# A change to a kernel

A Trainium2 kernel in Tile. Each change is traced through the code before it is run; then its result is given, and at the end why.

## The inputs

From the reference program:

~~~python
kernel_name = 'mk_gnn_resnorm_d1_gnn_r8_120e50'
_drawn_inputs = setup_inputs
def setup_inputs(seed: int=0):
    np.random.seed(seed)
    _w = jnp.asarray
    def _rec_inputs():
        import jax
        import jax.numpy as jnp
        _gk = jax.random.key(seed)
        x = -0.000202 + 1 * jax.random.normal(jax.random.fold_in(_gk, 1), (6250, 128), jnp.float32)
        src = jax.random.randint(jax.random.fold_in(_gk, 2), (100000,), 0, 6250, jnp.int32)
        dst = jnp.minimum((6250 * jax.random.uniform(jax.random.fold_in(_gk, 3), (100000,)) ** 2.0).astype(jnp.int32), 49999)
        _o = jnp.argsort(dst, stable=True)
        src = src[_o]
        dst = dst[_o]
        edge_attr_128 = -8.16379e-05 + 0.999858 * jax.random.normal(jax.random.fold_in(_gk, 12), (100000, 128), jnp.float32)
        return (x, src, dst, edge_attr_128)
    x, src, dst, edge_attr_128 = _rec_inputs()
    def _L0_gnn_setup():
        import jax, jax.numpy as jnp
        import numpy as np
        N, E, D = (6250, 100000, 128)
        SLOPE = 0.2
        key = jax.random.key(seed)
        ks = jax.random.split(key, 8)
        x = jax.random.normal(ks[0], (N, D), dtype=jnp.float32)
        alpha = jax.random.normal(ks[1], (E, D), dtype=jnp.float32)
        Wl = jax.random.normal(ks[2], (D, D), dtype=jnp.float32) / np.sqrt(D).astype(np.float32)
        bl = jax.random.normal(ks[3], (D,), dtype=jnp.float32) * 0.01
        Wr = jax.random.normal(ks[4], (D, D), dtype=jnp.float32) / np.sqrt(D).astype(np.float32)
        br = jax.random.normal(ks[5], (D,), dtype=jnp.float32) * 0.01
        src = jax.random.randint(ks[6], (E,), 0, N, dtype=jnp.int64)
        dst = jax.random.randint(ks[7], (E,), 0, N, dtype=jnp.int64)
        return {'x': x, 'alpha': alpha, 'Wl': Wl, 'bl': bl, 'Wr': Wr, 'br': br, 'src': src, 'dst': dst}
    _L0_gnn_all = _L0_gnn_setup()
    _L0_gnn_in = {k: v for k, v in _L0_gnn_all.items() if k in ('Wl', 'bl', 'Wr', 'br')}
    del _L0_gnn_all
    return {'x': x, 'src': src, 'dst': dst, 'edge_attr_128': edge_attr_128, 'L0_gnn_Wl': _L0_gnn_in['Wl'], 'L0_gnn_bl': _L0_gnn_in['bl'], 'L0_gnn_Wr': _L0_gnn_in['Wr'], 'L0_gnn_br': _L0_gnn_in['br']}
def setup_inputs(seed=0):
    import zlib
    import numpy as np
    out = dict(_drawn_inputs(seed))
    spreads = {}
    factors = {'L0_gnn_bl': 8.0, 'L0_gnn_br': 8.0}
    for name, (base, spread) in spreads.items():
        noise = np.random.default_rng([zlib.crc32(name.encode()), seed]).standard_normal(out[name].shape)
        drawn = base * np.exp(spread * noise) if base else spread * noise
        out[name] = jnp.asarray(drawn.astype(out[name].dtype))
    for name, factor in factors.items():
        out[name] = (out[name] * factor).astype(out[name].dtype)
    return out
~~~

## The kernel

This version passes the check below.

~~~python
from contextlib import ExitStack
import numpy as np
import concourse.bacc as bacc
import concourse.bass as bass
import concourse.tile as tile
from concourse import mybir
from concourse.bass_utils import run_bass_kernel_spmd
F32 = mybir.dt.float32
BF16 = mybir.dt.bfloat16
I32 = mybir.dt.int32
AF = mybir.ActivationFunctionType
OP = mybir.AluOpType
AX = mybir.AxisListType
ET = mybir.EngineType
D = 128
GE = 768
JT = GE // 128
HJ = 3
WIN = 112
AHEAD = 10
LOADS = 3
BMAX = 8
GX = 10
DECAY = 40.0
SCAT = 7
SL = WIN + 1
SLOPE = 0.2
EPS = 1e-5
TINY = 1e-30
DMIN = 1e-20
def groups_of(E):
    out, e, t = [], 0, 0
    while True:
        n = min(GE, E - e)
        J = -(-n // 128)
        out.append((e, -(-n // J), J, t))
        t += J
        if e + n >= E:
            return out, t
        e += GE - 1
def divisor(n, cap=128):
    return max(d for d in range(1, cap + 1) if n % d == 0)
def batches_of(G):
    body = G - SCAT
    tail = [2, 4]
    while tail and sum(tail) > body:
        tail.pop()
    body -= sum(tail)
    sizes = [BMAX] * (body // BMAX)
    if body % BMAX:
        sizes.append(body % BMAX)
    return sizes + tail[::-1] + [SCAT - 2, 2]
def gnn_kernel(tc, x, xT, srcT, drow, dA, dB, gmeta, gcol, alpha, WlrT, bl, br, ident, iota, dseq, sseq, out):
    nc = tc.nc
    NPAD, E = x.shape[0], dA.shape[0] * dA.shape[1]
    N = out.shape[0] - WIN
    GR, T = groups_of(E)
    G = len(GR)
    NB = NPAD // 128
    Pc, Cc = dA.shape
    with ExitStack() as top:
        const = top.enter_context(tc.tile_pool(name="const", bufs=1))
        dram = top.enter_context(tc.tile_pool(name="dram", bufs=1, space=bass.MemoryType.DRAM))
        hr = dram.tile([NPAD, 3 * D], BF16, name="hr")
        idt = const.tile([128, 128], F32, name="idt")
        hlx = dram.tile([NPAD, 2 * D], F32, name="hlx")
        rel = dram.tile([G, GE], BF16, name="rel")
        wlr = const.tile([128, 2 * D], F32, name="wlr")
        wl = wlr[:, :D]
        ones = const.tile([128, 1], F32, name="ones")
        flag = const.tile([1, 1], I32, name="flag")
        with ExitStack() as ctx:
            gx = ctx.enter_context(tc.tile_pool(name="gx", bufs=AHEAD + 2))
            ld = ctx.enter_context(tc.tile_pool(name="ld", bufs=LOADS + 1))
            wk = ctx.enter_context(tc.tile_pool(name="wk", bufs=2))
            ps = ctx.enter_context(tc.tile_pool(name="ps", bufs=1, space=bass.MemoryType.PSUM))
            ctx.enter_context(tc.manual_schedule())
            src_sb = const.tile([128, T], I32, name="src_sb")
            TX = GR[min(AHEAD, GX, G) - 1][3] + GR[min(AHEAD, GX, G) - 1][2]
            src_x = const.tile([128, TX], I32, name="src_x")
            nc.sync.dma_start(src_x, srcT[:, :TX])
            XG, AL, DR, HW, XW = {}, {}, {}, {}, {}
            OHT, OH, XT, S, R, SUM, DT, NT, CP, SC, HS, TM = ({} for _ in range(12))
            def gather(g):
                e0, npg, J, t0 = GR[g]
                XG[g] = gx.tile([128, JT, 2 * D], F32, name="xg")
                for j in range(J):
                    o, i = (XG[g][:npg, j, D:], x) if g < GX else (XG[g][:npg, j, :], hlx)
                    ix = src_x if t0 + j < TX else src_sb
                    nc.gpsimd.indirect_dma_start(
                        out=o, out_offset=None, in_=i,
                        in_offset=bass.IndirectOffsetOnAxis(ap=ix[:npg, t0 + j:t0 + j + 1], axis=0))
            for g in range(min(AHEAD, GX, G)):
                gather(g)
            nc.sync.dma_start(src_sb, srcT)
            gc = const.tile([128, -(-G // 128)], F32, name="gc")
            gci = const.tile([128, -(-G // 128)], I32, name="gci")
            nc.scalar.dma_start(gci, gcol)
            nc.vector.tensor_copy(gc, gci)
            nc.vector.memset(gc[0:1, 0:1], 0.0)
            for i in range(0, G, 128):
                n = min(128, G - i)
                di = wk.tile([128, GE], I32, name="di", bufs=1)
                nc.scalar.dma_start(di[:n], drow[i:i + n, :])
                do = wk.tile([128, GE], BF16, name="do", bufs=1)
                nc.vector.tensor_scalar(do[:n], di[:n], gc[:n, i // 128:i // 128 + 1], None, op0=OP.subtract)
                nc.scalar.dma_start(rel[i:i + n, :], do[:n])
            met = const.tile([128, 2, G], I32, name="met")
            nc.scalar.dma_start(met, bass.AP(tensor=gmeta.tensor, offset=gmeta.offset,
                                             ap=[[0, 128], [G, 2], [1, G]]))
            iop = const.tile([128, 1], F32, name="iop")
            nc.scalar.dma_start(iop, iota)
            nc.sync.dma_start(wlr, WlrT)
            bb = const.tile([128, 2, D], F32, name="bb")
            for i, b in enumerate((bl, br)):
                nc.scalar.dma_start(bb[:, i, :], bass.AP(tensor=b.tensor, offset=b.offset, ap=[[0, 128], [1, D]]))
            nc.scalar.dma_start(idt, ident)
            first, last = met[:, 0, :], met[:, 1, :]
            wf = const.tile([128, G], F32, name="wf")
            nc.vector.tensor_copy(wf, first)
            nc.vector.memset(wf[:, 0:1], 0.0)
            wi = const.tile([1, G], I32, name="wi")
            nc.vector.tensor_copy(wi, wf[0:1, :])
            scal = const.tile([128, G], F32, name="scal")
            nc.vector.tensor_copy(scal, iop.to_broadcast([128, G]))
            nc.vector.tensor_tensor(scal[0:1, :], last[0:1, :], wf[0:1, :], op=OP.subtract)
            nc.vector.memset(ones, 1.0)
            tiny = const.tile([128, 1], F32, name="tiny")
            nc.vector.memset(tiny, TINY)
            epsc = const.tile([128, 1], F32, name="epsc")
            nc.vector.memset(epsc, EPS)
            low = const.tile([SL, G], F32, name="low")
            bsum = const.tile([128, D], F32, name="bsum")
            nc.vector.tensor_add(bsum, bb[:, 0, :], bb[:, 1, :])
            idb = const.tile([128, 128], BF16, name="idb")
            nc.vector.tensor_copy(idb, idt)
            HWB, XWB = [], []
            for i in range(LOADS + 1):
                HWB.append(const.tile([SL, 3, D], BF16, name=f"hw{i}"))
                nc.vector.memset(HWB[i][0:1], 0.0)
            for i in range(LOADS + 5):
                XWB.append(const.tile([SL, D], F32, name=f"xw{i}"))
                nc.vector.memset(XWB[i][0:1], 0.0)
            CB = 4
            chunks = [(b, min(CB, NB - b)) for b in range(0, NB, CB)]
            xts, hb, hl, hh = {}, {}, {}, {}
            def table_load(i):
                b, k = chunks[i]
                xts[i] = wk.tile([128, CB * 128], F32, name="xts", tag="r", bufs=3)
                nc.sync.dma_start(xts[i][:, :k * 128], xT[:, b * 128:(b + k) * 128])
            def rows(i):
                b, k = chunks[i]
                return slice(b * 128, (b + k) * 128)
            for i in range(min(2, len(chunks))):
                table_load(i)
            for i in range(len(chunks) + 4):
                if i + 2 < len(chunks):
                    table_load(i + 2)
                if i < len(chunks):
                    b, k = chunks[i]
                    p = ps.tile([128, CB, D], F32, name="hs", bufs=2)
                    q = ps.tile([128, CB, D], F32, name="xtp", bufs=2)
                    for j in range(k):
                        nc.tensor.matmul(p[:, j], xts[i][:, j * 128:(j + 1) * 128], wlr[:, D:], start=True, stop=True)
                    for j in range(k):
                        nc.tensor.matmul(q[:, j], xts[i][:, j * 128:(j + 1) * 128], wl, start=True, stop=True)
                    hb[i] = wk.tile([128, CB, D], F32, name="hb", bufs=6)
                    nc.vector.tensor_tensor(hb[i][:, :k], p[:, :k], bsum[:, None, :].to_broadcast([128, k, D]),
                                            op=OP.add)
                n = len(chunks)
                if 0 <= i - 2 < n:
                    j, k = i - 2, chunks[i - 2][1]
                    nc.vector.tensor_tensor(hb[j][:, :k], hb[j][:, :k], hh[j][:, :k, 0, :], op=OP.subtract)
                if 0 <= i - 4 < n:
                    j, k = i - 4, chunks[i - 4][1]
                    nc.vector.tensor_tensor(hh[j][:, :k, 2, :], hb[j][:, :k], hh[j][:, :k, 1, :], op=OP.subtract)
                    nc.scalar.dma_start(hr[rows(j), :].rearrange("(k p) d -> p k d", p=128),
                                        hh[j][:, :k].rearrange("p k t d -> p k (t d)"))
                if 0 <= i - 1 < n:
                    j, k = i - 1, chunks[i - 1][1]
                    hh[j] = wk.tile([128, CB, 3, D], BF16, name="hh", tag="oh", bufs=5)
                    nc.scalar.activation(hh[j][:, :k, 0, :], hb[j][:, :k], AF.Copy)
                if 0 <= i - 3 < n:
                    j, k = i - 3, chunks[i - 3][1]
                    nc.scalar.activation(hh[j][:, :k, 1, :], hb[j][:, :k], AF.Copy)
                if i < n:
                    k = chunks[i][1]
                    hl[i] = wk.tile([128, CB, D], F32, name="hl", bufs=3)
                    nc.scalar.activation(hl[i][:, :k], q[:, :k], AF.Copy)
                    nc.sync.dma_start(hlx[rows(i), :D].rearrange("(k p) d -> p k d", p=128), hl[i][:, :k])
                    nc.sync.dma_start(hlx[rows(i), D:], x[rows(i), :])
            for g in range(GX, min(AHEAD, G)):
                gather(g)
            def loads(g):
                e0, npg, J, t0 = GR[g]
                AL[g] = ld.tile([128, JT, D], F32, name="al")
                nc.sync.dma_start(AL[g][:npg, :J, :], bass.AP(
                    tensor=alpha.tensor, offset=alpha.offset + e0 * D, ap=[[J * D, npg], [D, J], [1, D]]))
                DR[g] = ld.tile([128, GE], BF16, name="dr")
                nc.sync.dma_start(DR[g], bass.AP(tensor=rel.tensor, offset=rel.offset + g * GE, ap=[[0, 128], [1, GE]]))
            def win(g):
                return nc.values_load(wi[0:1, g:g + 1], engines=[ET.SP], min_val=0, max_val=N - 1,
                                      skip_runtime_bounds_check_because="dst holds node numbers")
            def windows(g):
                w = win(g)
                HW[g] = HWB[g % len(HWB)]
                nc.sync.dma_start(HW[g][1:SL].rearrange("p k d -> p (k d)"), hr[bass.ds(w, WIN), :])
                XW[g] = XWB[g % len(XWB)]
                nc.sync.dma_start(XW[g][1:SL], x[bass.ds(w, WIN), :])
            def halves(g):
                e0, npg, J, t0 = GR[g]
                return [(h, j0, min(HJ, J - j0)) for h, j0 in enumerate(range(0, J, HJ))]
            def onehot_rows(g):
                e0, npg, J, t0 = GR[g]
                OHT[g] = wk.tile([SL, GE], BF16, name="oht", bufs=3)
                n = npg * J
                nc.vector.tensor_scalar(OHT[g][:, :n], DR[g][:SL, :n], scal[:SL, g:g + 1], None, op0=OP.is_equal)
            def transposes(g):
                e0, npg, J, t0 = GR[g]
                OH[g] = wk.tile([128, JT, SL], F32, name="oh", tag="oh", bufs=5)
                if g < GX:
                    XT[g] = wk.tile([128, JT, 128], F32, name="xt", tag="xt")
                    for h, j0, k in halves(g):
                        p = ps.tile([128, HJ, 128], F32, name="xtp", bufs=2)
                        for j in range(k):
                            nc.tensor.transpose(p[:, j, :npg], XG[g][:npg, j0 + j, D:], idt[:npg, :npg])
                        nc.scalar.activation(XT[g][:, j0:j0 + k, :npg], p[:, :k, :npg], AF.Copy)
                q = ps.tile([128, JT, SL + 1], BF16, name="ohp")
                for j in range(J):
                    nc.tensor.transpose(q[:npg, j, :SL], OHT[g][:, j * npg:(j + 1) * npg], idb[:SL, :SL])
                nc.scalar.activation(OH[g][:npg, :J], q[:npg, :J, :SL], AF.Copy)
            def scores(g):
                e0, npg, J, t0 = GR[g]
                S[g] = wk.tile([128, JT, D], F32, name="s")
                for h, j0, k in halves(g):
                    p = ps.tile([128, HJ, D], F32, name="hs", bufs=2)
                    HS[g, h] = p
                    if g >= GX:
                        nc.tensor.matmul(p[:npg, :k, :], idt[:npg, :npg], XG[g][:npg, j0:j0 + k, :D],
                                         start=True, stop=False)
                    for j in range(k):
                        o = (j0 + j) * npg
                        if g < GX:
                            nc.tensor.matmul(p[:npg, j, :], XT[g][:, j0 + j, :npg], wl, start=True, stop=False)
                        for i in range(3):
                            nc.tensor.matmul(p[:npg, j, :], OHT[g][:, o:o + npg], HW[g][:, i, :],
                                             start=False, stop=(i == 2 and (g < GX or j == k - 1)))
            def times_alpha(g, h):
                e0, npg, J, t0 = GR[g]
                if h >= len(halves(g)):
                    return
                _, j0, k = halves(g)[h]
                m = wk.tile([128, 1], F32, name="m", bufs=4)
                nc.vector.tensor_tensor_reduce(
                    S[g][:npg, j0:j0 + k].rearrange("p j d -> p (j d)"),
                    HS[g, h][:npg, :k].rearrange("p j d -> p (j d)"),
                    AL[g][:npg, j0:j0 + k].rearrange("p j d -> p (j d)"),
                    scale=1.0, scalar=0.0 if h == 0 else TM[g][:npg], op0=OP.mult, op1=OP.max, accum_out=m[:npg])
                TM[g] = m
            def lrelu(g):
                e0, npg, J, t0 = GR[g]
                s = S[g][:npg, :J].rearrange("p j d -> p (j d)")
                nc.vector.scalar_tensor_tensor(s, s, SLOPE, s, op0=OP.mult, op1=OP.max)
            def group_max(g):
                e0, npg, J, t0 = GR[g]
                m = TM[g]
                TM[g] = ps.tile([128, 128], F32, name="tm")
                nc.tensor.transpose(TM[g][:, :npg], m[:npg].to_broadcast([npg, 128]), idt[:npg, :npg])
            TL = {}
            def shift0(g):
                npg = GR[g][1]
                TL[g] = wk.tile([128, 1], F32, name="tl")
                nc.vector.tensor_reduce(TL[g], TM[g][:, :npg], axis=AX.X, op=OP.max)
            def shift1(g):
                NT[g] = wk.tile([128, 1], F32, name="nt", bufs=3)
                if g == 0:
                    nc.vector.tensor_scalar(NT[g], TL[g], -1.0, None, op0=OP.mult)
                else:
                    nc.vector.tensor_scalar(NT[g], TL[g], CP[g], -1.0, op0=OP.max, op1=OP.mult)
            def shift2(g):
                if g + 1 < G:
                    CP[g + 1] = wk.tile([128, 1], F32, name="cp", bufs=3)
                    nc.vector.tensor_scalar(CP[g + 1], NT[g], -1.0, -DECAY, op0=OP.mult, op1=OP.add)
            def exps(g):
                e0, npg, J, t0 = GR[g]
                R[g] = wk.tile([128, JT, 2 * D], F32, name="r", tag="r", bufs=3)
                nc.scalar.activation(R[g][:npg, :J, :D], S[g][:npg, :J], AF.Exp, bias=NT[g][:npg], scale=1.0)
                if g > 0:
                    SC[g] = wk.tile([1, 1], F32, name="sc")
                    nc.scalar.activation(SC[g], NT[g - 1][0:1], AF.Exp, bias=NT[g][0:1], scale=-1.0)
            def weighted(g):
                e0, npg, J, t0 = GR[g]
                nc.vector.tensor_mul(R[g][:npg, :J, D:], R[g][:npg, :J, :D], XG[g][:npg, :J, D:])
            def sums(g, part):
                e0, npg, J, t0 = GR[g]
                js = list(range(J - 1, -1, -1))
                if part == 0:
                    SUM[g] = ps.tile([SL, 2 * D], F32, name="sum", bufs=2)
                for j in js[:J // 2] if part == 0 else js[J // 2:]:
                    nc.tensor.matmul(SUM[g], OH[g][:npg, j, :], R[g][:npg, j, :], start=(j == J - 1), stop=(j == 0))
            def carry(g):
                if g + 1 < G:
                    nc.scalar.activation(R[g + 1][0:1, 0, :], SUM[g][0:1, :], AF.Copy, scale=SC[g + 1])
                DT[g] = wk.tile([SL, D], F32, name="dt")
                nc.scalar.activation(DT[g], SUM[g][:, :D], AF.Identity, bias=tiny[:SL], scale=1.0)
                z = wk.tile([SL, D], F32, name="z", bufs=1)
                nc.scalar.activation(z, SUM[g][:, :D], AF.Relu, bias=ones[:SL], scale=-1.0 / DMIN, accum_out=low[:, g:g + 1])
            BT = {}
            bsz = batches_of(G)
            g0 = 0
            for bi, k in enumerate(bsz):
                for i in range(k):
                    BT[g0 + i] = (bi, i, k)
                g0 += k
            YB, MV, VV, RS, RD, ST = ({} for _ in range(6))
            def combine0(g):
                RD[g] = wk.tile([SL, D], F32, name="rd")
                nc.vector.reciprocal(RD[g], DT[g])
            def combine1(g):
                nc.vector.tensor_mul(RD[g], SUM[g][:, D:], RD[g])
            def combine2(g):
                bi, i, k = BT[g]
                if i == 0:
                    YB[bi] = wk.tile([SL, BMAX, D], F32, name="yb", bufs=4)
                    MV[bi] = wk.tile([SL, BMAX, 2], F32, name="mv", bufs=4)
                nc.vector.tensor_add(YB[bi][:, i, :], RD[g], XW[g])
            def combine3(g):
                bi, i, k = BT[g]
                ST[g] = wk.tile([SL, 6], F32, name="st")
                nc.vector.bn_stats(ST[g], YB[bi][:, i, :])
            def combine4(g):
                bi, i, k = BT[g]
                nc.vector.bn_aggr(MV[bi][:, i, :], ST[g])
            def rstd0(bi):
                k = bsz[bi]
                VV[bi] = wk.tile([SL, BMAX], F32, name="vv")
                nc.scalar.activation(VV[bi][:, :k], MV[bi][:, :k, 1], AF.Sqrt, bias=epsc[:SL], scale=1.0)
            def rstd1(bi):
                k = bsz[bi]
                RS[bi] = wk.tile([SL, 2, BMAX], F32, name="rs", bufs=4)
                nc.vector.reciprocal(RS[bi][:, 0, :k], VV[bi][:, :k])
                nc.vector.scalar_tensor_tensor(RS[bi][:, 1, :k], MV[bi][:, :k, 0], -1.0, RS[bi][:, 0, :k],
                                               op0=OP.mult, op1=OP.mult)
            def finish(g):
                bi, i, k = BT[g]
                o = wk.tile([SL, D], F32, name="o", bufs=6)
                nc.scalar.activation(o, YB[bi][:, i, :], AF.Identity, bias=RS[bi][:, 1, i:i + 1],
                                     scale=RS[bi][:, 0, i:i + 1])
                w = win(g)
                nc.sync.dma_start(out[bass.ds(w, WIN), :], o[1:SL])
            scat = []
            def finish_rows(g):
                bi, i, k = BT[g]
                o = wk.tile([SL, D], F32, name="o", bufs=6)
                nc.scalar.activation(o, YB[bi][:, i, :], AF.Identity, bias=RS[bi][:, 1, i:i + 1],
                                     scale=RS[bi][:, 0, i:i + 1])
                st = nc.gpsimd.indirect_dma_start(
                    out=out, out_offset=bass.IndirectOffsetOnAxis(ap=ridx[:, g - G + SCAT:g - G + SCAT + 1], axis=0),
                    in_=o, in_offset=None, bounds_check=N + WIN - 1, oob_is_err=False)
                for p in scat:
                    tc.declare_no_dep(st.ins, p.ins, reason="the rows of different groups")
                scat.append(st)
            ridx = const.tile([SL, SCAT], I32, name="ridx")
            def row_indices():
                g0 = G - SCAT
                node = wk.tile([SL, SCAT], F32, name="node", bufs=1)
                past = wk.tile([SL, SCAT], F32, name="past", bufs=1)
                nc.vector.tensor_scalar(node, wf[:SL, g0:], iop[:SL], None, op0=OP.add)
                nc.vector.tensor_tensor(past[:, :SCAT - 1], wf[:SL, g0 + 1:], wf[:SL, g0:G - 1], op=OP.subtract)
                nc.vector.memset(past[:, SCAT - 1:], float(WIN))
                nc.vector.tensor_scalar(past, past, iop[:SL], float(4 * (N + WIN)), op0=OP.is_le, op1=OP.mult)
                nc.vector.memset(past[0:1], float(4 * (N + WIN)))
                nc.vector.tensor_tensor(ridx, node, past, op=OP.add)
            pending, todo0, todo1 = [], [], []
            for g in range(min(LOADS, G)):
                loads(g)
                windows(g)
            onehot_rows(0)
            chk = const.tile([128, 8], F32, name="chk")
            def checks():
                nc.vector.memset(chk, 0.0)
                da = wk.tile([Pc, Cc], I32, name="da", tag="xt")
                db = wk.tile([Pc, Cc], I32, name="db", tag="xt")
                nc.sync.dma_start(da, dA)
                nc.sync.dma_start(db, dB)
                junk = wk.tile([128, max(Cc, G)], F32, name="junk", bufs=1)
                nc.vector.scalar_tensor_tensor(junk[:Pc, :Cc], da, 1.0, db, op0=OP.mult,
                                               op1=OP.not_equal, accum_out=chk[:Pc, 0:1])
                nc.vector.scalar_tensor_tensor(junk[:Pc, :Cc], da, 1.0, db, op0=OP.mult,
                                               op1=OP.is_gt, accum_out=chk[:Pc, 1:2])
                nc.vector.scalar_tensor_tensor(junk[:1, :G], last[:1], -float(WIN - 1), wf[:1], op0=OP.add,
                                               op1=OP.is_gt, accum_out=chk[:1, 2:3])
                nc.vector.tensor_scalar(chk[:1, 3:4], wf[:1, G - 1:G], float(N - WIN), None, op0=OP.is_lt)
            def combine(g):
                for f in (combine0, combine1, combine2, combine3, combine4):
                    f(g)
            def flush(n):
                for _ in range(n):
                    if pending:
                        finish(pending.pop(0))
            for t in range(G):
                a, c, d, e = t - 1, t - 2, t - 3, t - 4
                A, C, DD, EE = 0 <= a, 0 <= c, 0 <= d, 0 <= e
                if EE:
                    carry(e)
                flush(1 if t < G - 24 else 2)
                if A:
                    scores(a)
                    times_alpha(a, 0)
                if t + 1 < G:
                    onehot_rows(t + 1)
                if A:
                    times_alpha(a, 1)
                transposes(t)
                if DD:
                    sums(d, 0)
                if A:
                    group_max(a)
                if DD:
                    sums(d, 1)
                if C:
                    weighted(c)
                if EE:
                    combine0(e)
                if A:
                    lrelu(a)
                if EE:
                    combine1(e)
                if A:
                    shift0(a)
                if EE:
                    combine2(e)
                if A:
                    shift1(a)
                    exps(a)
                if EE:
                    combine3(e)
                if A:
                    shift2(a)
                for bi in todo1:
                    rstd1(bi)
                    g1 = sum(bsz[:bi + 1])
                    pending += range(g1 - bsz[bi], g1)
                for bi in todo0:
                    rstd0(bi)
                todo1, todo0 = todo0, []
                if EE:
                    combine4(e)
                    if BT[e][1] == BT[e][2] - 1:
                        todo0.append(BT[e][0])
                if t == G // 2:
                    checks()
                    row_indices()
                if t + AHEAD < G:
                    gather(t + AHEAD)
                if t + LOADS < G:
                    loads(t + LOADS)
                    windows(t + LOADS)
            z = G - 1
            nb = len(bsz)
            carry(z - 3)
            for bi in todo1:
                rstd1(bi)
                g1 = sum(bsz[:bi + 1])
                pending += range(g1 - bsz[bi], g1)
            assert not todo0
            sums(z - 2, 0)
            sums(z - 2, 1)
            combine(z - 3)
            weighted(z - 1)
            scores(z)
            times_alpha(z, 0)
            times_alpha(z, 1)
            carry(z - 2)
            sums(z - 1, 0)
            group_max(z)
            sums(z - 1, 1)
            lrelu(z)
            shift0(z)
            shift1(z)
            exps(z)
            flush(G)
            combine(z - 2)
            rstd0(nb - 2)
            weighted(z)
            carry(z - 1)
            sums(z, 0)
            sums(z, 1)
            rstd1(nb - 2)
            combine(z - 1)
            for g in range(G - SCAT, z - 1):
                finish_rows(g)
            carry(z)
            combine(z)
            rstd0(nb - 1)
            rstd1(nb - 1)
            finish_rows(z - 1)
            finish_rows(z)
            good = wk.tile([SL, G], F32, name="good", bufs=1)
            nc.vector.tensor_scalar(good, low, 0.0, None, op0=OP.is_le)
            nc.vector.memset(good[0:1], 0.0)
            nc.vector.tensor_reduce(chk[:SL, 6:7], good, axis=AX.X, op=OP.add)
            pt = ps.tile([1, 8], F32, name="tm")
            nc.tensor.matmul(pt, ones, chk, start=True, stop=True)
            fl = const.tile([1, 8], F32, name="fl")
            nc.vector.tensor_copy(fl, pt)
            df = const.tile([1, 4], F32, name="df")
            nc.vector.tensor_scalar(df[:, 0:1], fl[:, 0:1], float(G), None, op0=OP.add)
            nc.vector.tensor_tensor(df[:, 1:2], df[:, 0:1], fl[:, 6:7], op=OP.not_equal)
            nc.vector.tensor_reduce(df[:, 2:3], fl[:, 1:4], axis=AX.X, op=OP.add)
            nc.vector.tensor_tensor(flag, df[:, 1:2], df[:, 2:3], op=OP.add)
        bad = nc.values_load(flag[0:1, 0:1], min_val=0, max_val=1 << 20, skip_runtime_bounds_check_because="only compared with zero")
        with tc.If(bad > 0):
            general_path(tc, x, alpha, dseq, sseq, hr, idt, wl, out)
def general_path(tc, x, alpha, dseq, sseq, hr, idt, wl, out):
    nc = tc.nc
    N, E = out.shape[0] - WIN, dseq.shape[0] * dseq.shape[1]
    P = dseq.shape[1]
    C = dseq.shape[0]
    NPAD = -(-N // 128) * 128
    with ExitStack() as ctx:
        tb = ctx.enter_context(tc.tile_pool(name="tb", bufs=1))
        wk = ctx.enter_context(tc.tile_pool(name="gwk", bufs=1))
        ps = ctx.enter_context(tc.tile_pool(name="gps", bufs=1, space=bass.MemoryType.PSUM))
        MX = tb.tile([128, NPAD], F32, name="MX")
        DN = tb.tile([128, NPAD, 2], F32, name="DN")
        nc.vector.memset(MX, -3.0e38)
        nc.vector.memset(DN, 0.0)
        def scores(i):
            ii = wk.tile([P, 2], I32, name="ii")
            nc.sync.dma_start(ii[:, 0:1], sseq[bass.ds(i, 1), :].rearrange("a p -> p a"))
            nc.sync.dma_start(ii[:, 1:2], dseq[bass.ds(i, 1), :].rearrange("a p -> p a"))
            dr = wk.tile([1, P], I32, name="gdr")
            nc.sync.dma_start(dr, dseq[bass.ds(i, 1), :])
            al = wk.tile([P, D], F32, name="gal")
            nc.sync.dma_start(al, alpha[bass.ds(i * P, P), :])
            xg = wk.tile([P, D], F32, name="gxg")
            nc.gpsimd.indirect_dma_start(out=xg, out_offset=None, in_=x,
                                         in_offset=bass.IndirectOffsetOnAxis(ap=ii[:, 0:1], axis=0))
            hg = wk.tile([P, 3, D], BF16, name="ghg")
            nc.gpsimd.indirect_dma_start(out=hg.rearrange("p k d -> p (k d)"), out_offset=None, in_=hr,
                                         in_offset=bass.IndirectOffsetOnAxis(ap=ii[:, 1:2], axis=0))
            p = ps.tile([128, P], F32, name="gp")
            nc.tensor.transpose(p, xg, idt[:P, :P])
            xt = wk.tile([128, P], F32, name="gxt")
            nc.vector.tensor_copy(xt, p)
            q = ps.tile([P, D], F32, name="gq")
            nc.tensor.matmul(q, xt, wl, start=True, stop=True)
            s = wk.tile([P, D], F32, name="gs")
            nc.vector.tensor_add(s, hg[:, 0, :], hg[:, 1, :])
            nc.vector.tensor_add(s, s, hg[:, 2, :])
            nc.vector.tensor_add(s, q, s)
            nc.vector.tensor_mul(s, s, al)
            nc.vector.scalar_tensor_tensor(s, s, SLOPE, s, op0=OP.mult, op1=OP.max)
            r = ps.tile([128, P], F32, name="gr")
            nc.tensor.transpose(r, s, idt[:P, :P])
            lt = wk.tile([128, P], F32, name="glt")
            nc.vector.tensor_copy(lt, r)
            return dr, xt, lt
        with tc.For_i(0, C, 1) as i:
            dr, xt, lt = scores(i)
            for e in range(P):
                d = nc.values_load(dr[0:1, e:e + 1], engines=[ET.DVE], min_val=0, max_val=N - 1,
                                   skip_runtime_bounds_check_because="dst holds node numbers")
                nc.vector.tensor_tensor(MX[:, bass.ds(d, 1)], MX[:, bass.ds(d, 1)], lt[:, e:e + 1], op=OP.max)
        with tc.For_i(0, C, 1) as i:
            dr, xt, lt = scores(i)
            ex = wk.tile([128, P, 2], F32, name="gex")
            for e in range(P):
                d = nc.values_load(dr[0:1, e:e + 1], engines=[ET.DVE], min_val=0, max_val=N - 1,
                                   skip_runtime_bounds_check_because="dst holds node numbers")
                nc.vector.tensor_tensor(lt[:, e:e + 1], lt[:, e:e + 1], MX[:, bass.ds(d, 1)], op=OP.subtract)
            nc.scalar.activation(ex[:, :, 0], lt, AF.Exp)
            nc.vector.tensor_mul(ex[:, :, 1], ex[:, :, 0], xt)
            for e in range(P):
                d = nc.values_load(dr[0:1, e:e + 1], engines=[ET.DVE], min_val=0, max_val=N - 1,
                                   skip_runtime_bounds_check_because="dst holds node numbers")
                nc.vector.tensor_tensor(DN[:, bass.ds(d, 1), :], DN[:, bass.ds(d, 1), :], ex[:, e:e + 1, :], op=OP.add)
        eps = wk.tile([128, 1], F32, name="geps")
        nc.vector.memset(eps, EPS)
        for b in range(0, N, 128):
            n = min(128, N - b)
            m = wk.tile([128, 128], F32, name="gm")
            nc.vector.tensor_scalar(m[:, :n], DN[:, b:b + n, 0], TINY, None, op0=OP.max)
            nc.vector.reciprocal(m[:, :n], m[:, :n])
            nc.vector.tensor_mul(m[:, :n], m[:, :n], DN[:, b:b + n, 1])
            p = ps.tile([128, D], F32, name="gp2")
            nc.tensor.transpose(p[:n], m[:, :n], idt)
            xr = wk.tile([128, D], F32, name="gxr")
            nc.sync.dma_start(xr[:n], x[b:b + n, :])
            nc.vector.tensor_add(xr[:n], xr[:n], p[:n])
            st = wk.tile([128, 6], F32, name="gst")
            mv = wk.tile([128, 2], F32, name="gmv")
            nc.vector.bn_stats(st[:n], xr[:n])
            nc.vector.bn_aggr(mv[:n], st[:n])
            nc.scalar.activation(mv[:n, 1:2], mv[:n, 1:2], AF.Sqrt, bias=eps[:n], scale=1.0)
            nc.vector.reciprocal(mv[:n, 1:2], mv[:n, 1:2])
            nc.vector.tensor_scalar(xr[:n], xr[:n], mv[:n, 0:1], mv[:n, 1:2], op0=OP.subtract, op1=OP.mult)
            nc.sync.dma_start(out[b:b + n, :], xr[:n])
def layout(x, src, dst, edge_attr_128, L0_gnn_Wl, L0_gnn_bl, L0_gnn_Wr, L0_gnn_br):
    x, src, dst, alpha, Wl, bl, Wr, br = (
        np.asarray(v) for v in (x, src, dst, edge_attr_128, L0_gnn_Wl, L0_gnn_bl, L0_gnn_Wr, L0_gnn_br))
    N, E = x.shape[0], src.shape[0]
    GR, T = groups_of(E)
    NPAD = -(-(N + WIN) // 128) * 128
    G = len(GR)
    ER = max(GR[-1][0] + GR[-1][1] * GR[-1][2], E)
    srcT = np.zeros((128, T), src.dtype)
    drow = np.full((G, GE), -1, dst.dtype)
    for g, (e0, npg, J, t0) in enumerate(GR):
        n = npg * J
        pad = np.zeros(n, src.dtype)
        m = min(n, E - e0)
        pad[:m] = src[e0:e0 + m]
        srcT[:npg, t0:t0 + J] = pad.reshape(npg, J)
        pad = np.full(n, -1, dst.dtype)
        pad[:m] = dst[e0:e0 + m]
        drow[g, :n] = pad.reshape(npg, J).T.reshape(-1)
    first = dst[[e0 for e0, _, _, _ in GR]]
    last = dst[[min(e0 + npg * J, E) - 1 for e0, npg, J, _ in GR]]
    gcol = np.zeros((128, -(-G // 128)), dst.dtype)
    for g in range(G):
        gcol[g % 128, g // 128] = first[g]
    if ER > E:
        alpha = np.concatenate([alpha, np.zeros((ER - E, D), alpha.dtype)])
    Pc = divisor(E)
    xp = np.zeros((NPAD, D), x.dtype)
    xp[:N] = x
    c = np.ascontiguousarray
    return dict(
        x=xp, xT=c(xp.T), srcT=srcT, drow=drow,
        dA=c(dst.reshape(Pc, -1)), dB=c(np.append(dst[1:], dst[-1:]).reshape(Pc, -1)),
        gmeta=c(np.stack([first, last])), gcol=gcol,
        alpha=c(alpha), WlrT=c(np.concatenate([Wl.T, Wr.T], axis=1)), bl=c(bl.reshape(1, D)), br=c(br.reshape(1, D)),
        ident=np.eye(128, dtype=np.float32), iota=np.arange(-1, 127, dtype=np.float32).reshape(128, 1),
        dseq=c(dst.reshape(-1, Pc)), sseq=c(src.reshape(-1, Pc)))
def kernel(**inputs):
    arrays = layout(**inputs)
    nc = bacc.Bacc("TRN2", target_bir_lowering=False, num_devices=1)
    args = [nc.dram_tensor(f"in_{n}", v.shape, mybir.dt.from_np(v.dtype), kind="ExternalInput").ap()
            for n, v in arrays.items()]
    N = inputs["x"].shape[0]
    out = nc.dram_tensor("out", (N + WIN, D), F32, kind="ExternalOutput").ap()
    with tile.TileContext(nc) as tc:
        gnn_kernel(tc, *args, out)
    r = run_bass_kernel_spmd(nc, [{f"in_{n}": v for n, v in arrays.items()}], core_ids=[0])
    return r.results[0]["out"][:N]
~~~

## The check

Each version is built for the chip and then run in the instruction-level simulator with its race detector on. The run must end, and the outputs must be finite and agree with the reference within bounds. A version can fail by a data race, a semaphore race, a deadlock, NaN or inf, wrong values, a read of memory that it has not written, or a refusal by the build. The simulator fills memory that was never written with NaN and refuses most reads of bytes that still belong to an earlier tile. Tile gives a tile its slot at its first write; tiles of one tag take their slots in the order in which the code first writes them, while other ready work may be reordered; a deadlock over slots is found when the kernel is built.

## Change 1, to the kernel above

~~~diff
--- before.py
+++ after.py
@@ -23,6 +23,7 @@
 GX = 10
 DECAY = 40.0
 SCAT = 7
+LASTB = 2
 SL = WIN + 1
 SLOPE = 0.2
 EPS = 1e-5
@@ -49,7 +50,7 @@
     sizes = [BMAX] * (body // BMAX)
     if body % BMAX:
         sizes.append(body % BMAX)
-    return sizes + tail[::-1] + [SCAT - 2, 2]
+    return sizes + tail[::-1] + [SCAT - LASTB, LASTB]
 def gnn_kernel(tc, x, xT, srcT, drow, dA, dB, gmeta, gcol, alpha, WlrT, bl, br, ident, iota, dseq, sseq, out):
     nc = tc.nc
     NPAD, E = x.shape[0], dA.shape[0] * dA.shape[1]
@@ -295,12 +296,13 @@
                 e0, npg, J, t0 = GR[g]
                 js = list(range(J - 1, -1, -1))
                 if part == 0:
-                    SUM[g] = ps.tile([SL, 2 * D], F32, name="sum", bufs=2)
+                    SUM[g] = ps.tile([SL, 2 * D], F32, name="xtp" if g >= G - 2 else "sum", bufs=2)
                 for j in js[:J // 2] if part == 0 else js[J // 2:]:
                     nc.tensor.matmul(SUM[g], OH[g][:npg, j, :], R[g][:npg, j, :], start=(j == J - 1), stop=(j == 0))
             def carry(g):
                 if g + 1 < G:
                     nc.scalar.activation(R[g + 1][0:1, 0, :], SUM[g][0:1, :], AF.Copy, scale=SC[g + 1])
+            def denominators(g):
                 DT[g] = wk.tile([SL, D], F32, name="dt")
                 nc.scalar.activation(DT[g], SUM[g][:, :D], AF.Identity, bias=tiny[:SL], scale=1.0)
                 z = wk.tile([SL, D], F32, name="z", bufs=1)
@@ -398,17 +400,17 @@
                 for _ in range(n):
                     if pending:
                         finish(pending.pop(0))
-            for t in range(G):
+            for t in range(G - 1):
                 a, c, d, e = t - 1, t - 2, t - 3, t - 4
                 A, C, DD, EE = 0 <= a, 0 <= c, 0 <= d, 0 <= e
                 if EE:
                     carry(e)
+                    denominators(e)
                 flush(1 if t < G - 24 else 2)
                 if A:
                     scores(a)
                     times_alpha(a, 0)
-                if t + 1 < G:
-                    onehot_rows(t + 1)
+                onehot_rows(t + 1)
                 if A:
                     times_alpha(a, 1)
                 transposes(t)
@@ -458,44 +460,85 @@
                     windows(t + LOADS)
             z = G - 1
             nb = len(bsz)
-            carry(z - 3)
-            for bi in todo1:
+            def ready(bi):
                 rstd1(bi)
                 g1 = sum(bsz[:bi + 1])
-                pending += range(g1 - bsz[bi], g1)
+                pending.extend(range(g1 - bsz[bi], g1))
+            carry(z - 4)
+            flush(2)
+            scores(z - 1)
+            times_alpha(z - 1, 0)
+            transposes(z)
+            sums(z - 3, 0)
+            times_alpha(z - 1, 1)
+            denominators(z - 4)
+            sums(z - 3, 1)
+            group_max(z - 1)
+            lrelu(z - 1)
+            shift0(z - 1)
+            shift1(z - 1)
+            exps(z - 1)
+            shift2(z - 1)
+            scores(z)
+            weighted(z - 2)
+            carry(z - 3)
+            times_alpha(z, 0)
+            times_alpha(z, 1)
+            for bi in todo1:
+                ready(bi)
             assert not todo0
             sums(z - 2, 0)
+            group_max(z)
             sums(z - 2, 1)
-            combine(z - 3)
-            weighted(z - 1)
-            scores(z)
-            times_alpha(z, 0)
-            times_alpha(z, 1)
-            carry(z - 2)
-            sums(z - 1, 0)
-            group_max(z)
-            sums(z - 1, 1)
             lrelu(z)
             shift0(z)
             shift1(z)
             exps(z)
             flush(G)
-            combine(z - 2)
-            rstd0(nb - 2)
+            weighted(z - 1)
+            carry(z - 2)
+            sums(z - 1, 0)
+            sums(z - 1, 1)
+            combine(z - 4)
+            denominators(z - 3)
             weighted(z)
             carry(z - 1)
             sums(z, 0)
             sums(z, 1)
+            combine0(z - 3)
+            denominators(z - 2)
+            combine1(z - 3)
+            combine2(z - 3)
+            combine3(z - 3)
+            combine0(z - 2)
+            denominators(z - 1)
+            combine4(z - 3)
+            if LASTB == 3:
+                rstd0(nb - 2)
+            combine1(z - 2)
+            combine2(z - 2)
+            combine3(z - 2)
+            combine0(z - 1)
+            denominators(z)
+            combine4(z - 2)
+            if LASTB == 2:
+                rstd0(nb - 2)
+            combine1(z - 1)
+            combine2(z - 1)
             rstd1(nb - 2)
-            combine(z - 1)
-            for g in range(G - SCAT, z - 1):
+            combine3(z - 1)
+            for g in range(G - SCAT, G - LASTB):
                 finish_rows(g)
-            carry(z)
-            combine(z)
+            combine0(z)
+            combine4(z - 1)
+            combine1(z)
+            combine2(z)
+            combine3(z)
+            combine4(z)
             rstd0(nb - 1)
             rstd1(nb - 1)
-            finish_rows(z - 1)
-            finish_rows(z)
+            for g in range(G - LASTB, G):
+                finish_rows(g)
             good = wk.tile([SL, G], F32, name="good", bufs=1)
             nc.vector.tensor_scalar(good, low, 0.0, None, op0=OP.is_le)
             nc.vector.memset(good[0:1], 0.0)
~~~

### Trace

1. The diff in order.
   - `LASTB = 2` is added. `batches_of` ends in `[SCAT - LASTB, LASTB]`, which is still [5, 2].
   - `sums`: SUM[g] takes the name "xtp" for g >= G-2 and "sum" otherwise, with bufs=2 either way.
   - `carry` is split. `denominators(g)` now writes DT ("dt"), z and low[:, g].
   - The main loop runs `range(G - 1)` and calls `denominators(e)` after `carry(e)`. `onehot_rows(t + 1)` loses its guard.
   - The epilogue is rewritten: `ready` is added, the old t=z trip is unrolled, and the last five combines are interleaved.

2. Sizes. E=100000 and the stride is GE-1=767. The first e with e+768 >= 100000 is 130*767=99710, so G=131 and z=130. The last group has n=290, J=3, npg=97. Batches: body=131-7-6=118, giving [8]*14, [6], [4, 2], [5, 2]. That is nb=19, with batch 16 = groups 122..123, batch 17 = 124..128 and batch 18 = 129..130.

3. Loop ends. At t=0, `onehot_rows(1)` is called; at t=129, `onehot_rows(130)`. The guard was always true in this range. Gathers stop at t=120, and loads and windows at t=127, so both cover group 130. The last trip has a=128, c=127, d=126, e=125. The epilogue must supply `transposes(z)`, `scores(z-1)`, `scores(z)`, `sums` from z-3, `weighted` from z-2, `carry` from z-4 and `combine` from z-4. All are printed.

4. Does `assert not todo0` hold? Batch 16 ends at 123, so `combine4(123)` at t=127 appends 16. `rstd0(16)` runs at t=128 and `rstd1(16)` at t=129. `combine4(125)` appends nothing, because BT[125]=(17,1,5). Both lists are empty, so the assert holds. The pending groups 122 and 123 are drained by `flush(2)`.

5. Are R rows overwritten wrongly? `weighted(g)` writes row 0 of R[g], so `carry(g-1)` must follow it. The orders are weighted(z-2) then carry(z-3), weighted(z-1) then carry(z-2), weighted(z) then carry(z-1), each before the matching `sums`. Row 0 holds the carried sum each time.

6. SBUF tags in code order.
   - "dt", 2 slots: denominators(z-2) follows combine0(z-4), denominators(z-1) follows combine0(z-3), and denominators(z) follows combine0(z-2).
   - "rd": combine0(z-2) follows combine2(z-4), combine0(z-1) follows combine2(z-3), and combine0(z) follows combine2(z-2).
   - "st": combine3(z-1) follows combine4(z-3), and combine3(z) follows combine4(z-2).
   - "sc": SC[z-1] follows carry(z-4), and SC[z] follows carry(z-3).
   - "r", 3 slots: R[z] needs R[z-3], which sums(z-3,1) finishes earlier.

   Each old tile's last reader stands before the new first write.

7. PSUM banks: hs 2, xtp 2, ohp 1, tm 1, sum 2, so 8 banks are full. Is "xtp" free for SUM[129] and SUM[130]? Its last users are the matmuls and copies of the table loop and `transposes(g)` with g < GX=10, all long past. A [113, 256] F32 tile is 1024 bytes of a 2048-byte bank, so it fits. Only one accumulation group is open per bank, and j=J-1 carries start=True.

8. "sum", 2 slots. SUM[z-5] and SUM[z-4] hold them at loop end. `sums(z-3, 0)` takes the slot of SUM[z-5], whose last reader `combine1(z-5)` ran at t=129. SUM[z-2] is g=128, and 128 >= 129 is false, so it also uses "sum" and needs the slot of SUM[z-4]. The readers of SUM[z-4] are `carry(z-4)`, `denominators(z-4)` and `nc.vector.tensor_mul(RD[g], SUM[g][:, D:], RD[g])` in `combine1(z-4)`. The last sits in `combine(z-4)`, placed after `sums(z-1, 1)`, well after `sums(z-2, 0)`. In the old code the t=z trip ran `combine1(z-4)` before `sums(z-2, 0)`. This is the only inverted tag found.

9. Does the inversion close a cycle? PE in code order: `scores(z)`, `sums(z-2, 0)`, `group_max(z)`, `sums(z-2, 1)`. DVE in code order: `times_alpha(z, 0)`, `lrelu(z)`, `shift0(z)`, `shift1(z)`, `weighted(z-1)`, then `combine(z-4)`. `shift0(z)` reads TM[z], which `group_max(z)` writes. In code order the chain is: the first matmul of `sums(z-2, 0)` waits for `combine1(z-4)`, which is behind `shift0(z)` on DVE, which waits for `group_max(z)`, which is behind that matmul on PE. This is a closed ring.

10. Could reordering break it? `combine0(z-4)` and `combine1(z-4)` need only DT[z-4], SUM[z-4] and a free RD slot; none depends on SUM[z-2]. `group_max(z)` depends only on m and on the TM slot that `shift0(z-1)` frees. If the scheduler may lift either past the blocked work, the ring opens. The code runs under `tc.manual_schedule()`, whose exact rule is not printed. The hand-placed halves `sums(d, 0)`, `group_max(a)`, `sums(d, 1)` fit a schedule that keeps written order on each engine. The Trainium skill's PSUM page says VectorE queues are strict FIFO and TensorE matmuls start and complete in program order. An emitted ring would therefore not dissolve on the chip.

11. Remaining places. `rstd0(nb - 2)` follows `combine4(z-2)`, so MV[17] columns 0..4 are all written. `rstd1(nb - 2)` precedes finish_rows(124..128). `rstd1(nb - 1)` precedes groups 129 and 130. All of low[:, 0..130] is written before `good`, since `denominators` reaches z. "m" with 4 slots and "hs" with 2 are freed by `times_alpha(z-1, ·)` ahead of `scores(z)`. No wrong value or stale read is visible.

12. Weighing. The arithmetic, the new "xtp" banks and the SBUF slots hold up. The one serious fault is the third "sum" tile, SUM[z-2], written before `combine1(z-4)` releases SUM[z-4], with a ring through `group_max(z)` and `shift0(z)`. If written order is kept, the build should report a deadlock over slots. If ready work may pass the blocked matmul, the version should pass. The manual schedule tilts the forecast to deadlock.

Verdict before the run: it deadlocks (chance of passing: 40 in 100).

### Result

The version deadlocked.

~~~text
DeadlockException: Deadlock detected!
Tile sum_14346 (needed by I-14347, InstMatmult from kernel.py::301) is waiting for a slot of tag 'sum' (without tag= or offset=, a tile's tag is its name) of pool 'ps' (bufs=2); all of that tag's slots are held by sum_14229, sum_14304.
If the tiles on a line above must be live at the same time, raise bufs= for their tag or give some of them another tag.
  line 687, in kernel: with tile.TileContext(nc) as tc:
~~~

## Trying a fix

Steps 8 and 9 already found this fault: sum_14346, waiting for tag 'sum' of pool 'ps' with bufs=2, is most likely SUM[z-2]. The holders sum_14229 and sum_14304 are then SUM[z-4] and SUM[z-3]. The repair must give SUM[z-2] a slot that needs no combine.

~~~diff
--- before.py
+++ after.py
@@ -297,5 +297,5 @@
                 js = list(range(J - 1, -1, -1))
                 if part == 0:
-                    SUM[g] = ps.tile([SL, 2 * D], F32, name="xtp" if g >= G - 2 else "sum", bufs=2)
+                    SUM[g] = ps.tile([SL, 2 * D], F32, name="xtp" if g >= G - 2 else "hs" if g == G - 3 else "sum", bufs=2)
                 for j in js[:J // 2] if part == 0 else js[J // 2:]:
                     nc.tensor.matmul(SUM[g], OH[g][:npg, j, :], R[g][:npg, j, :], start=(j == J - 1), stop=(j == 0))
~~~

SUM[z-2] now follows the score tiles in tag "hs". Group z has one half, so the slot wanted is that of HS[z-1, 1], freed by times_alpha(z-1, 1) ahead of shift0(z); the ring opens. No "hs" tile comes later, the 1024 bytes fit the bank, and PSUM stays at eight banks. SUM[z-4] to SUM[z] then hold five separate slots. A remaining risk is another fault in the rewritten epilogue, hidden by the build's refusal; the recounted tags show none. Chance of passing: 88 in 100.

The patched version passed the check.

The run confirms that the slot deadlock is gone and that no second fault lay behind it in the check; the patched version was not run on a chip. The line that differs moves SUM[z-2] alone, the last tile of tag "sum", so the tile that waited was SUM[z-2]. The patch cures the fault and adds no order to the drain; the two "xtp" tiles and the re-ordered drain stay. The cause's "must give SUM[z-2] a slot that needs no combine" is too strict: writing `combine0(z - 4)` and `combine1(z - 4)` ahead of `shift0(z)` would open the ring too.

## Why change 1 failed

A tile's slot stays held until every use of the tile is done, here until its last reader is done; that is Tile's rule. Under a manual schedule, a tile that takes such a slot must therefore not have its first write, on its own engine, ahead of work which that reader's engine needs first. Before the change the trip t=z ran `combine1(e)` with e=z-4 ahead of `sums(z - 2, 0)`, so the release never stood behind the new tile's write.

On a chip. The build stops while the instructions are being ordered, so no program exists and nothing reaches a chip.

The trace in hindsight. Steps 8 and 9 decided it, and they hold. The recount agrees: 131 groups, last npg 97 and J=3, 19 batches, group 128 on "sum" before the repair. Step 11 is false in `"m" with 4 slots and "hs" with 2 are freed by times_alpha(z-1, ·)`: for "hs" it holds, but the last "m" of group z-1 is read by `group_max(z-1)`, and `times_alpha(z, 0)` takes the slot of group z-2's first "m", last read by `times_alpha(z-2, 1)`; both stand in workable order. Step 1 is false in `the last five combines are interleaved`: `combine(z - 4)` is written whole, and only the last four are interleaved. Step 10 left the rule of `manual_schedule` open; the result shows that no reordering opened the ring. Step 7 is borne out by the patched version, which keeps SUM[129] and SUM[130] on "xtp".

To carry over. When a drain is re-ordered by hand under a manual schedule, list for each tag the tile that needs the next slot and, for each engine, the last use of the tile that holds it, and check that no such use stands, on its own engine, behind work that depends on something queued after the new tile's first write.
